# A change to a kernel

A Trainium2 kernel in Tile for eight cores. Each change is traced through the code before it is run; then its result is given, and at the end why.

## The inputs

From the reference program:

~~~python
kernel_name = 'mk_conv_preact_d2_conv_nchw768_ffd36f'
def setup_float32(seed: int = 0):
    np.random.seed(seed)
    _w = jnp.asarray
    def _rec_inputs():
        import jax
        import jax.numpy as jnp
        _gk = jax.random.key(0)
        x = -0.0001538 + 1 * jax.random.normal(jax.random.fold_in(_gk, 1), (8, 768, 32, 32), jnp.float32)
        return x
    x = _rec_inputs()
    def _L0_conv_setup():
        import jax, jax.numpy as jnp
        import numpy as np
        NUM_HEADS = 12
        key = jax.random.key(0)
        k1, k2, k3 = jax.random.split(key, 3)
        B, C, H, W = (8, 768, 32, 32)
        x = jax.random.normal(k1, (B, C, H, W), dtype=jnp.float32)
        W_qkv = jax.random.normal(k2, (3 * C, C), dtype=jnp.float32) * C ** (-0.5)
        W_proj = jax.random.normal(k3, (C, C), dtype=jnp.float32) * C ** (-0.5)
        b_proj = jnp.zeros((C,), dtype=jnp.float32)
        return {'x': x, 'W_qkv': W_qkv, 'W_proj': W_proj, 'b_proj': b_proj}
    _L0_conv_all = _L0_conv_setup()
    _L0_conv_in = {k: v for k, v in _L0_conv_all.items() if k in ('W_qkv', 'W_proj', 'b_proj', )}
    del _L0_conv_all
    def _L1_conv_setup():
        import jax, jax.numpy as jnp
        import numpy as np
        K = 7
        PAD = K // 2
        EPS = 1e-12
        def _offsets():
            offs = []
            offs += [(i, i) for i in range(K)]
            offs += [(i, K // 2) for i in range(K)]
            offs += [(i, K - 1 - i) for i in range(K)]
            offs += [(K // 2, i) for i in range(K)]
            return offs
        key = jax.random.key(0)
        k1, k2, k3 = jax.random.split(key, 3)
        B, C, H, W = (8, 768, 64, 64)
        OUT_C = 768
        feature = jax.random.normal(k1, (B, C, H, W), dtype=jnp.float32)
        conv_w = jax.random.normal(k2, (OUT_C, C + 4 * K), dtype=jnp.float32) * 0.02
        conv_b = jax.random.normal(k3, (OUT_C,), dtype=jnp.float32) * 0.02
        return {'feature': feature, 'conv_w': conv_w, 'conv_b': conv_b}
    _L1_conv_all = _L1_conv_setup()
    _L1_conv_in = {k: v for k, v in _L1_conv_all.items() if k in ('conv_w', 'conv_b', )}
    del _L1_conv_all
    return {
        "x": x,
        "L0_conv_W_qkv": _L0_conv_in["W_qkv"],
        "L0_conv_W_proj": _L0_conv_in["W_proj"],
        "L0_conv_b_proj": _L0_conv_in["b_proj"],
        "L1_conv_conv_w": _L1_conv_in["conv_w"],
        "L1_conv_conv_b": _L1_conv_in["conv_b"],
    }
def setup_inputs():
    return {k: jnp.asarray(v).astype(jnp.bfloat16) for k, v in setup_float32(0).items()}
~~~

## The kernel

This version passes the check below.

~~~python
import numpy as np
from contextlib import ExitStack
from functools import partial as F
from concourse import bass, mybir
from concourse.libnrt import PhysicalAddress, logical_to_physical_core_id, get_dma_mask_from_physical
FP32 = mybir.dt.float32
BF16 = mybir.dt.bfloat16
I32 = mybir.dt.int32
AF = mybir.ActivationFunctionType
ALU = mybir.AluOpType
AX = mybir.AxisListType
POOL = mybir.EngineType.Pool
SP = mybir.EngineType.SP
P = 128
T = 6
N = 1024
HN = 512
STRIDES = (33, 32, 31, 1)
def input_shard_spec():
    return {"x": (("core_a", "core_b"), None, None, None)}
def _const_tables():
    blk = np.zeros((P, P), np.float32)
    for g in range(32):
        blk[4 * g:4 * g + 4, 4 * g:4 * g + 4] = 0.25
    offs = [(i, i) for i in range(7)] + [(i, 3) for i in range(7)] + [(i, 6 - i) for i in range(7)] + [(3, i) for i in range(7)]
    mask = np.zeros((N, 28), np.float32)
    for k, (r, c) in enumerate(offs):
        for y in range(32):
            for z in range(32):
                if 0 <= y + r - 3 < 32 and 0 <= z + c - 3 < 32:
                    mask[32 * y + z, k] = 1.0
    return np.concatenate([blk, blk * (2.0 / 3.0)], 1).astype(np.float32), np.ascontiguousarray(mask.reshape(2, 4, P, 28).transpose(0, 2, 1, 3))
def kernel(tc, ins, outs):
    nc = tc.nc
    x_d = ins["x"]
    wq_d = ins["L0_conv_W_qkv"]
    wp_d = ins["L0_conv_W_proj"]
    bp_d = ins["L0_conv_b_proj"]
    wc_d = ins["L1_conv_conv_w"]
    bc_d = ins["L1_conv_conv_b"]
    out = outs[0]
    blk_np, mask_np = _const_tables()
    ident_d = nc.inline_tensor(np.eye(P, dtype=np.float32), name="ident_tab")
    blk_d = nc.inline_tensor(blk_np, name="blk_tab")
    mask_d = nc.inline_tensor(mask_np, name="mask_tab")
    gd = [nc.dram_tensor(f"g_band{ph}", [P, 4, 328], BF16) for ph in range(2)]
    rd = [nc.dram_tensor(f"rn_row{ph}", [1, 776], BF16) for ph in range(2)]
    with ExitStack() as ctx:
        const = ctx.enter_context(tc.sbuf_pool(name="const", bufs=1))
        big = ctx.enter_context(tc.sbuf_pool(name="big", bufs=1))
        wrk = ctx.enter_context(tc.sbuf_pool(name="wrk", bufs=2))
        ear_ctx = ctx.enter_context(ExitStack())
        ear = ear_ctx.enter_context(tc.sbuf_pool(name="ear", bufs=1))
        s_sp = nc.sync.partition_id() % 2
        s_act = nc.scalar.partition_id() % 2
        xts = [ear.tile([P, T, N], BF16, name=f"xt{ph}") for ph in range(2)]
        def load_x(ph, engs):
            xv = x_d[ph].rearrange("(p t) h w -> p t (h w)", t=T)
            for t in range(0, T, 2):
                for half in range(2):
                    eng, s = engs[half]
                    off = s * HN if half == 0 else HN - s * HN
                    eng.dma_start(out=xts[ph][:, t:t + 2, HN * half:HN * half + HN], in_=xv[:, t:t + 2, bass.ds(off, HN)])
        load_x(0, [(nc.sync, s_sp), (nc.scalar, s_act)])
        ident = const.tile([P, P], BF16, name="ident")
        nc.gpsimd.dma_start(out=ident[:], in_=ident_d[:, :])
        blk = const.tile([P, 2, P], FP32, name="blk")
        nc.gpsimd.dma_start(out=blk[:].rearrange("p a b -> p (a b)"), in_=blk_d[:, :])
        wraws = []
        def load_wr(hp):
            for w in range(2):
                wr = ear.tile([P, 768], BF16, name=f"wr{hp}_{w}", tag="wr", bufs=4)
                nc.sync.dma_start(out=wr[:], in_=wq_d[bass.ds(s_sp * 384 + (768 * (1 + w) + 128 * hp), 128), :])
                wraws.append(wr)
        load_wr(0)
        load_wr(1)
        wpr = ear.tile([P, T, 768], BF16, name="wpr", tag="wraw")
        wpv = wp_d.rearrange("(p t) c -> p t c", t=T)
        nc.sync.dma_start(out=wpr[:, :, 0:384], in_=wpv[:, :, bass.ds(s_sp * 384, 384)])
        nc.sync.dma_start(out=wpr[:, :, 384:768], in_=wpv[:, :, bass.ds(384 - s_sp * 384, 384)])
        load_x(1, [(nc.sync, s_sp), (nc.sync, s_sp)])
        bpr = const.tile([P, T], FP32, name="bpr")
        nc.gpsimd.dma_start(out=bpr[:], in_=bp_d.rearrange("(p t) -> p t", t=T))
        bcr = const.tile([P, T], FP32, name="bcr")
        nc.gpsimd.dma_start(out=bcr[:], in_=bc_d.rearrange("(p t) -> p t", t=T))
        maskt = const.tile([P, 4, 28], FP32, name="maskt")
        nc.sync.dma_start(out=maskt[:].rearrange("p j k -> p (j k)"),
                          in_=mask_d[bass.ds(s_sp, 1), :, :, :].rearrange("o p j k -> (o p) (j k)"))
        ones = const.tile([P, 8], BF16, name="ones")
        nc.vector.memset(ones[:], 1.0)
        for ph in range(2):
            nc.gpsimd.dma_start(out=rd[ph][0:1, 0:8], in_=ones[0:1, :])
        Or = [[ear.tile([P, 4, P], BF16, name=f"Or{ph}_{hp}") for hp in range(3)] for ph in range(2)]
        hl = [big.tile([P, 2, T, 96], BF16, name=f"hl{ph}") for ph in range(2)]
        ed = [big.tile([P, 2, T, 96], BF16, name=f"ed{ph}") for ph in range(2)]
        str_ = [const.tile([P, 2], FP32, name=f"str{ph}") for ph in range(2)]
        Gb = [big.tile([P, 4, 328], BF16, name=f"Gb{ph}") for ph in range(2)]
        for ph in range(2):
            nc.gpsimd.memset(Gb[ph][:, :, 0:4], 0.0)
            nc.gpsimd.memset(Gb[ph][:, :, 324:328], 0.0)
        psW = ctx.enter_context(tc.psum_pool(name="psW", bufs=2))
        ps_ctx = ctx.enter_context(ExitStack())
        psA = ps_ctx.enter_context(tc.psum_pool(name="psA", bufs=2))
        psB = ps_ctx.enter_context(tc.psum_pool(name="psB", bufs=1))
        def rsqrt(v, shape, name):
            y = wrk.tile(shape, FP32, name=f"{name}_y", tag=f"rq_y{shape[1]}")
            h = wrk.tile(shape, I32, name=f"{name}_h", tag=f"rq_h{shape[1]}")
            q = wrk.tile(shape, FP32, name=f"{name}_q", tag=f"rq_q{shape[1]}")
            nc.vector.tensor_scalar(out=h[:], in0=v.bitcast(I32), scalar1=1, scalar2=None, op0=ALU.logical_shift_right)
            nc.vector.tensor_scalar(out=y[:].bitcast(I32), in0=h[:], scalar1=-1.0, scalar2=float(0x5f3759df), op0=ALU.mult, op1=ALU.add)
            for _ in range(3):
                nc.vector.tensor_mul(q[:], y[:], y[:])
                nc.vector.scalar_tensor_tensor(out=q[:], in0=q[:], scalar=-0.5, in1=v, op0=ALU.mult, op1=ALU.mult)
                nc.vector.scalar_tensor_tensor(out=y[:], in0=q[:], scalar=1.5, in1=y[:], op0=ALU.add, op1=ALU.mult)
            return y
        def group_affine(st, name):
            ps = psW.tile([P, 2], FP32, name=f"{name}_ps", tag="w")
            nc.tensor.matmul(ps[:], lhsT=blk[:, 0, :], rhs=st[:], start=True, stop=True)
            mv = wrk.tile([P, 2], FP32, name=f"{name}_mv", tag="ga0")
            nc.vector.tensor_copy(mv[:], ps[:])
            var = wrk.tile([P, 1], FP32, name=f"{name}_var", tag="ga1")
            nc.vector.tensor_mul(var[:], mv[:, 0:1], mv[:, 0:1])
            nc.vector.tensor_sub(var[:], mv[:, 1:2], var[:])
            nc.vector.tensor_scalar(out=var[:], in0=var[:], scalar1=0.0, scalar2=1e-5, op0=ALU.max, op1=ALU.add)
            rstd = rsqrt(var[:], [P, 1], name)
            nmr = wrk.tile([P, 1], FP32, name=f"{name}_nmr", tag="ga4")
            nc.vector.tensor_scalar(out=nmr[:], in0=mv[:, 0:1], scalar1=rstd[:], scalar2=-1.0, op0=ALU.mult, op1=ALU.mult)
            return rstd, nmr
        epst = const.tile([P, 1], FP32, name="epst")
        nc.vector.memset(epst[:], 1e-5)
        def group_affine_act(terms, name):
            ps = psW.tile([P, 2], FP32, name=f"{name}_ps", tag="w")
            for i, (w, st) in enumerate(terms):
                nc.tensor.matmul(ps[:], lhsT=blk[:, w, :], rhs=st, start=(i == 0), stop=(i == len(terms) - 1))
            mv = wrk.tile([P, 2], FP32, name=f"{name}_mv", tag="ga0")
            nc.vector.tensor_copy(mv[:], ps[:])
            nv = wrk.tile([P, 1], FP32, name=f"{name}_nv", tag="ga1")
            nc.vector.scalar_tensor_tensor(out=nv[:], in0=mv[:, 0:1], scalar=mv[:, 0:1], in1=mv[:, 1:2], op0=ALU.mult, op1=ALU.subtract)
            nc.vector.tensor_scalar(out=nv[:], in0=nv[:], scalar1=0.0, scalar2=None, op0=ALU.min)
            std = wrk.tile([P, 1], FP32, name=f"{name}_sd", tag="ga2")
            nc.scalar.activation(std[:], nv[:], AF.Sqrt, bias=epst[:], scale=-1.0)
            rstd = wrk.tile([P, 1], FP32, name=f"{name}_rstd", tag="ga3")
            nc.vector.reciprocal(rstd[:], std[:])
            nmr = wrk.tile([P, 1], FP32, name=f"{name}_nmr", tag="ga4")
            nc.vector.tensor_scalar(out=nmr[:], in0=mv[:, 0:1], scalar1=rstd[:], scalar2=-1.0, op0=ALU.mult, op1=ALU.mult)
            return rstd, nmr
        def gate(inst):
            if anchor:
                tc.add_manual_dep(inst.ins, anchor[-1].ins.name, mybir.DependencyInfo(mybir.DependencyClass.NoSync, mybir.DependencyReason.DATA), reason="keep behind")
        anchor = []
        bst1 = [const.tile([P, 12, 6], FP32, name=f"bst1_{ph}") for ph in range(2)]
        xns = {}
        gn1 = {}
        def gn1_stat(ph, t):
            for h in range(2):
                b = nc.vector.bn_stats(out=bst1[ph][:, 2 * t + h, :], in_=xts[ph][:, t, HN * h:HN * h + HN])
                gate(b)
        def mean_e2(bst, name):
            mv = wrk.tile([P, 2], FP32, name=f"{name}_m", tag="me0")
            nc.vector.bn_aggr(out=mv[:], in_=bst)
            st = wrk.tile([P, 2], FP32, name=f"{name}_s", tag="me1")
            nc.vector.tensor_copy(st[:, 0:1], mv[:, 0:1])
            nc.vector.scalar_tensor_tensor(out=st[:, 1:2], in0=mv[:, 0:1], scalar=mv[:, 0:1], in1=mv[:, 1:2], op0=ALU.mult, op1=ALU.add)
            return st
        def gn1_affine(ph):
            gn1[ph] = group_affine(mean_e2(bst1[ph][:], "g1b"), f"gn1_{ph}")
        def gn1_first():
            accs = const.tile([P, 4, 2], FP32, name="accs")
            acts = [(1, 0), (1, 1), (3, 0), (5, 1)]
            k = 0
            for t in range(T):
                for h in range(2):
                    sl = slice(HN * h, HN * h + HN)
                    if (t, h) in acts:
                        i = acts.index((t, h))
                        junk = wrk.tile([P, HN], BF16, name="junk", tag="junk")
                        nc.scalar.activation(junk[:], xts[0][:, t, sl], AF.Identity, scale=1.0 / 6144.0, accum_out=accs[:, i, 0:1])
                        junk = wrk.tile([P, HN], BF16, name="junk", tag="junk")
                        nc.scalar.activation(junk[:], xts[0][:, t, sl], AF.Square, scale=6144.0 ** -0.5, accum_out=accs[:, i, 1:2])
                    else:
                        nc.vector.bn_stats(out=bst1[0][:, k, :], in_=xts[0][:, t, sl])
                        k += 1
            st8 = mean_e2(bst1[0][:, 0:8, :], "g1a")
            gn1[0] = group_affine_act([(0, accs[:, i, :]) for i in range(4)] + [(1, st8[:])], "gn1_0")
        def gn1_apply(ph, half):
            if half == 0:
                xns[ph] = ear.tile([P, T, N], BF16, name=f"xn{ph}", tag="xn")
            rstd, nmr = gn1[ph]
            sl = slice(HN * half, HN * half + HN)
            for t in range(T):
                if ph == 0 and t >= 4:
                    nc.scalar.activation(xns[ph][:, t, sl], xts[ph][:, t, sl], AF.Identity, bias=nmr[:], scale=rstd[:])
                else:
                    nc.vector.tensor_scalar(out=xns[ph][:, t, sl], in0=xts[ph][:, t, sl], scalar1=rstd[:], scalar2=nmr[:], op0=ALU.mult, op1=ALU.add)
        wkv = [ear.tile([P, T, 256], BF16, name=f"wkv{hp}") for hp in range(3)]
        def kv_transpose(hp, w, copy=nc.vector.tensor_copy):
            wrv = wraws[2 * hp + w][:].rearrange("p (c t) -> p t c", t=T)
            ps = psW.tile([P, T, 128], BF16, name="wt_ps", tag="w")
            for t in range(T):
                nc.tensor.transpose(ps[:, t, :], wrv[:, t, :], ident[:])
            copy(wkv[hp][:, :, 128 * w:128 * w + 128], ps[:])
        wpT = ear.tile([P, 6, T, 128], BF16, name="wpT")
        wcT = big.tile([P, T, T, 128], BF16, name="wcT")
        wkT = big.tile([28, T, 128], BF16, name="wkT")
        def p_transpose(j):
            ps = psW.tile([P, T, 128], BF16, name="wt_ps", tag="w")
            for to in range(T):
                nc.tensor.transpose(ps[:, to, :], wpr[:, to, 128 * j:128 * j + 128], ident[:])
            nc.vector.tensor_copy(wpT[:, j, :, :], ps[:])
        wcr_box = []
        def load_wc():
            wcr = ear.tile([P, T, 796], BF16, name="wcr", tag="wraw")
            nc.sync.dma_start(out=wcr[:], in_=wc_d.rearrange("(p t) c -> p t c", t=T))
            wcr_box.append(wcr)
        def c_transpose(to):
            wcr = wcr_box[0]
            wv = wcr[:, to, 0:768].rearrange("p (c t) -> p t c", t=T)
            ps = psW.tile([P, T, 128], BF16, name="wt_ps", tag="w")
            for t in range(T):
                nc.tensor.transpose(ps[:, t, :], wv[:, t, :], ident[:])
            nc.vector.tensor_copy(wcT[:, to, :, :], ps[:])
        def k_transpose():
            wcr = wcr_box[0]
            ps = psW.tile([28, T, 128], BF16, name="wk_ps", tag="w")
            for to in range(T):
                nc.tensor.transpose(ps[:, to, :], wcr[:, to, 768:796], ident[:])
            nc.vector.tensor_copy(wkT[:], ps[:])
        aT = [ear.tile([P, 6, HN], BF16, name=f"aT{ph}") for ph in range(2)]
        x1 = [big.tile([P, T, HN], BF16, name=f"x1_{ph}") for ph in range(2)]
        x1a = ear.tile([P, T, HN], BF16, name="x1a")
        SC = 0.125 / (63.0 * 63.0)
        bsts, vsbs, stats, abs_, Os = {}, {}, {}, {}, {}
        def qkv_unit(ph, hp, j2):
            if j2 == 0:
                bsts[ph, hp] = wrk.tile([P, 8, 4, 6], FP32, name="bst", tag="bst")
                vsbs[ph, hp] = ear.tile([P, 8, 2, 65], BF16, name="vsb", tag="vsb", bufs=2)
                nc.vector.memset(vsbs[ph, hp][:, :, :, 64:65], 1.0)
            bst = bsts[ph, hp]
            ps = psW.tile([P, 2, 256], FP32, name="qkv_ps", tag="w")
            for jj in range(2):
                j = 2 * j2 + jj
                for t in range(T):
                    nc.tensor.matmul(ps[:, jj, :], lhsT=xns[ph][:, t, 128 * j:128 * j + 128], rhs=wkv[hp][:, t, :], start=(t == 0), stop=(t == T - 1))
            for jj in range(2):
                j = 2 * j2 + jj
                for q in range(4):
                    nc.vector.bn_stats(out=bst[:, j, q, :], in_=ps[:, jj, 64 * q:64 * q + 64])
            if (ph, hp) == (0, 0):
                nc.scalar.copy(vsbs[ph, hp][:, 2 * j2:2 * j2 + 2, :, 0:64], ps[:, :, 128:256].rearrange("p j (h d) -> p j h d", h=2))
            else:
                anchor.append(nc.vector.tensor_copy(
                    vsbs[ph, hp][:, 2 * j2:2 * j2 + 2, :, 0:64],
                    ps[:, :, 128:256].rearrange("p j (h d) -> p j h d", h=2)))
        def var_unit(ph, hp):
            bst = bsts[ph, hp]
            dif = wrk.tile([P, 8, 4], FP32, name="dif", tag="dif")
            nc.vector.tensor_sub(dif[:], bst[:, :, :, 1], bst[:, :, :, 4])
            nc.vector.tensor_mul(dif[:], dif[:], dif[:])
            s2 = wrk.tile([P, 8, 4], FP32, name="s2", tag="s2")
            nc.vector.tensor_add(s2[:], bst[:, :, :, 2], bst[:, :, :, 5])
            m2 = wrk.tile([P, 8, 4], FP32, name="m2", tag="m2")
            nc.vector.scalar_tensor_tensor(out=m2[:], in0=dif[:], scalar=16.0, in1=s2[:], op0=ALU.mult, op1=ALU.add)
            bm = wrk.tile([P, 2], FP32, name="bm", tag="bm")
            nc.vector.reduce_max(bm[:], m2[:, :, 0:2].rearrange("p j h -> p h j"), axis=AX.X)
            bg = wrk.tile([P, 2], FP32, name="bg", tag="bg")
            nc.gpsimd.partition_all_reduce(bg[:], bm[:], P, bass.bass_isa.ReduceOp.max)
            av = wrk.tile([P, 8, 2], BF16, name="av", tag="av")
            nc.vector.tensor_copy(av[:], m2[:, :, 2:4])
            bsc = wrk.tile([P, 2, 8], FP32, name="bsc", tag="bsc")
            for h in range(2):
                nc.vector.tensor_scalar(out=bsc[:, h, :], in0=m2[:, :, h], scalar1=bg[:, h:h + 1], scalar2=SC, op0=ALU.subtract, op1=ALU.mult)
            stats[ph, hp] = (bsc, av)
        def ab_unit(ph, hp, h):
            _, av = stats[ph, hp]
            ab = psA.tile([P, N], FP32, name="ab")
            for j in range(8):
                nc.tensor.matmul(ab[:, 128 * j:128 * j + 128], lhsT=av[:, j, h:h + 1].to_broadcast([P, P]), rhs=ident[:], start=True, stop=True)
            abs_[ph, hp, h] = ab
        def own_T(ph, hp):
            ps = psW.tile([P, HN], BF16, name="aT_ps", tag="w")
            for j in range(4):
                nc.tensor.transpose(ps[:, 128 * j:128 * j + 128], Os[ph, hp][:, j, :], ident[:])
            nc.vector.tensor_copy(aT[ph][:, hp, :], ps[:])
        def recv_T(ph, hp):
            ps = psW.tile([P, HN], BF16, name="aT_ps", tag="w")
            for j in range(4):
                nc.tensor.transpose(ps[:, 128 * j:128 * j + 128], Or[ph][hp][:, j, :], ident[:])
            nc.vector.tensor_copy(aT[ph][:, 3 + hp, :], ps[:])
        def spread(bg, left):
            n = -(-len(bg) // left)
            for _ in range(n):
                bg.pop(0)()
        def attn(ph, hp, bg):
            bsc, _ = stats[ph, hp]
            O = ear.tile([P, 8, 128], BF16, name="O", tag="O", bufs=2)
            Os[ph, hp] = O
            for h in range(2):
                ab = abs_[ph, hp, h]
                acc = psB.tile([P, 2, 512], FP32, name="acc")
                for t in range(8):
                    E = wrk.tile([P, N], BF16, name="E", tag="E", bufs=6)
                    nc.scalar.activation(E[:], ab[:], AF.Exp, scale=bsc[:, h, t:t + 1])
                    for j in range(8):
                        c0 = 65 * (j % 4)
                        nc.tensor.matmul(acc[:, j // 4, c0:c0 + 65], lhsT=E[:, 128 * j:128 * j + 128], rhs=vsbs[ph, hp][:, t, h, :],
                                         start=(t == 0 and j % 4 == 0), stop=(t == 7), skip_group_check=True)
                    if bg:
                        spread(bg, 16 - 8 * h - t)
                accv = acc[:, :, 0:260].rearrange("p b (j d) -> p b j d", d=65)
                rc = wrk.tile([P, 2, 4, 1], FP32, name="rc", tag="rc")
                nc.vector.reciprocal(rc[:], accv[:, :, :, 64:65])
                for b in (1, 0):
                    nc.vector.tensor_mul(O[:, 4 * b:4 * b + 4, 64 * h:64 * h + 64], accv[:, b, :, 0:64], rc[:, b].to_broadcast([P, 4, 64]))
        def proj_mm(pool, tag, ph, chunks, to):
            ps = pool.tile([P, HN], FP32, name="pj_ps", tag=tag)
            for i, ch in enumerate(chunks):
                nc.tensor.matmul(ps[:], lhsT=wpT[:, ch, to, :], rhs=aT[ph][:, ch, :], start=(i == 0), stop=(i == len(chunks) - 1))
            return ps
        bst2 = const.tile([P, T, 6], FP32, name="bst2")
        def proj_a(to):
            ps = proj_mm(psW, "w", 0, range(6), to)
            nc.vector.scalar_tensor_tensor(out=x1[0][:, to, :], in0=ps[:], scalar=bpr[:, to:to + 1], in1=xts[0][:, to, 0:HN], op0=ALU.add, op1=ALU.add)
            nc.vector.bn_stats(out=bst2[:, to, :], in_=x1[0][:, to, :])
        def proj_b1(to):
            ps = proj_mm(psW, "w", 1, (0, 1, 3, 4), to)
            nc.vector.scalar_tensor_tensor(out=x1a[:, to, :], in0=ps[:], scalar=bpr[:, to:to + 1], in1=xts[1][:, to, 0:HN], op0=ALU.add, op1=ALU.add)
        sum1 = const.tile([P, T], FP32, name="sum1")
        sq1 = const.tile([P, T], FP32, name="sq1")
        def proj_b2(pool, tag, to):
            ps = proj_mm(pool, tag, 1, (2, 5), to)
            nc.vector.scalar_tensor_tensor(out=x1[1][:, to, :], in0=ps[:], scalar=0.0, in1=x1a[:, to, :], op0=ALU.add, op1=ALU.add,
                                           accum_out=sum1[:, to:to + 1])
            junk = wrk.tile([P, HN], BF16, name="junk", tag="junk")
            nc.scalar.activation(junk[:], x1[1][:, to, :], AF.Square, accum_out=sq1[:, to:to + 1])
        fp = [big.tile([P, T, 22, 32], BF16, name=f"fp{ph}") for ph in range(2)]
        st2 = [const.tile([P, 2], FP32, name=f"st2_{ph}") for ph in range(2)]
        corr = [big.tile([28, HN], BF16, name=f"corr{ph}") for ph in range(2)]
        ot = [big.tile([P, T, HN], BF16, name=f"ot{ph}") for ph in range(2)]
        gn2, Ss, Rss = {}, {}, {}
        def half_stats(ph):
            if ph == 0:
                st = mean_e2(bst2[:], "g2a")
                nc.vector.tensor_scalar(out=st2[0][:], in0=st[:], scalar1=0.5, scalar2=None, op0=ALU.mult)
            else:
                nc.vector.reduce_sum(st2[1][:, 0:1], sum1[:], axis=AX.X)
                nc.vector.reduce_sum(st2[1][:, 1:2], sq1[:], axis=AX.X)
                nc.vector.tensor_scalar(out=st2[1][:], in0=st2[1][:], scalar1=1.0 / 6144.0, scalar2=None, op0=ALU.mult)
        def gn2_affine(ph):
            if ph == 1:
                gn2[ph] = group_affine_act([(0, st2[ph][:]), (0, str_[ph][:])], "gn2_1")
                return
            st = wrk.tile([P, 2], FP32, name="st2t")
            nc.vector.tensor_add(st[:], st2[ph][:], str_[ph][:])
            gn2[ph] = group_affine(st, f"gn2_{ph}")
        def f_apply(ph, t):
            rstd, nmr = gn2[ph]
            nc.vector.tensor_scalar(out=fp[ph][:, t, 3:19, :], in0=x1[ph][:, t, :].rearrange("p (h w) -> p h w", w=32), scalar1=rstd[:], scalar2=nmr[:], op0=ALU.mult, op1=ALU.add)
        def f_halo(ph, side):
            rstd, nmr = gn2[ph]
            r0 = 0 if side == 0 else 19
            nc.vector.tensor_scalar(out=fp[ph][:, :, r0:r0 + 3, :], in0=hl[ph][:, side, :, :].rearrange("p t (h w) -> p t h w", w=32), scalar1=rstd[:], scalar2=nmr[:], op0=ALU.mult, op1=ALU.add)
        def gram(pool, tag, ph, j):
            ps = pool.tile([P, 320], FP32, name="g_ps", tag=tag)
            for t in range(T):
                nc.tensor.matmul(ps[:], lhsT=fp[ph][:, t, 3 + 4 * j:7 + 4 * j, :].rearrange("p h w -> p (h w)"),
                                 rhs=fp[ph][:, t, 4 * j:4 * j + 10, :].rearrange("p h w -> p (h w)"), start=(t == 0), stop=(t == T - 1))
            nc.vector.tensor_copy(Gb[ph][:, j, 4:324], ps[:])
        def skew(ph):
            eng = nc.scalar if ph == 1 else nc.sync
            eng.dma_start(out=gd[ph][:, :, :], in_=Gb[ph][:])
            S = big.tile([P, 4, 199], BF16, name=f"S{ph}")
            eng.dma_start(out=S[:], in_=bass.AP(gd[ph], 1, [[4 * 328 + 1, P], [328, 4], [1, 199]]))
            Ss[ph] = S
        sqs = {}
        def square(ph, t):
            f2 = fp[ph][:, t, :, :].rearrange("p h w -> p (h w)")
            if ph == 0:
                sq = ear.tile([P, 704], BF16, name="sqf", tag="sqf", bufs=T)
                nc.vector.tensor_mul(sq[:], f2, f2)
                sqs[ph, t] = sq[:]
            else:
                sq = wrk.tile([P, N], BF16, name="sqe", tag="E", bufs=6)
                nc.scalar.activation(sq[:, 0:704], f2, AF.Square)
                sqs[ph, t] = sq[:, 0:704]
        def norms(ph):
            ps = psW.tile([P, 8], FP32, name="n_ps", tag="w")
            for q in range(6):
                m = min(128, 704 - 128 * q)
                for t in range(T):
                    nc.tensor.matmul(ps[0:m, q:q + 1], lhsT=sqs[ph, t][:, 128 * q:128 * q + m], rhs=ones[:, 0:1],
                                     start=(q == 0 and t == 0), stop=(t == T - 1), skip_group_check=True)
            ss = wrk.tile([P, 6], FP32, name="ss", tag="ss")
            nc.vector.memset(ss[:], 1.0)
            nc.vector.tensor_scalar(out=ss[:, 0:5], in0=ps[:, 0:5], scalar1=1e-24, scalar2=None, op0=ALU.max)
            nc.vector.tensor_scalar(out=ss[0:64, 5:6], in0=ps[0:64, 5:6], scalar1=1e-24, scalar2=None, op0=ALU.max)
            rnb = wrk.tile([P, 6], BF16, name="rnb", tag="rnb")
            if ph == 1:
                sd = wrk.tile([P, 6], FP32, name="sd", tag="sd")
                nc.scalar.activation(sd[:], ss[:], AF.Sqrt)
                with nc.allow_low_precision("bf16 norms"):
                    nc.vector.reciprocal(rnb[:], sd[:])
            else:
                rn = rsqrt(ss[:], [P, 6], "rn")
                nc.vector.tensor_copy(rnb[:], rn[:])
            eng = nc.scalar if ph == 1 else nc.sync
            eng.dma_start(out=rd[ph][0, 3:771].rearrange("(q p) -> p q", p=P), in_=rnb[:])
            R = big.tile([P, 4, 199], BF16, name=f"R{ph}")
            eng.dma_start(out=R[:], in_=bass.AP(rd[ph], 0, [[1, P], [128, 4], [1, 199]]))
            M = wrk.tile([P, 4, 28], FP32, name="M", tag="M")
            nc.vector.tensor_mul(M[:], maskt[:], R[:, :, 99:100].to_broadcast([P, 4, 28]))
            Rss[ph] = (R, M)
        def corr_unit(ph):
            S, (R, M) = Ss[ph], Rss[ph]
            C = wrk.tile([P, 4, 28], FP32, name="C", tag="C")
            for fi, st in enumerate(STRIDES):
                s0 = 99 - 3 * st
                sl = slice(s0, s0 + 6 * st + 1, st)
                nc.vector.tensor_mul(C[:, :, 7 * fi:7 * fi + 7], S[:, :, sl], R[:, :, sl])
            Cb = wrk.tile([P, 4, 28], BF16, name="Cb", tag="Cb")
            nc.vector.tensor_mul(Cb[:], C[:], M[:])
            ps = psW.tile([28, HN], BF16, name="ct_ps", tag="w")
            for j in range(4):
                nc.tensor.transpose(ps[:, 128 * j:128 * j + 128], Cb[:, j, :], ident[:])
            nc.vector.tensor_copy(corr[ph][:], ps[:])
        cvs = {}
        def conv_main(pool, tag, ph, to):
            ps = pool.tile([P, HN], FP32, name="cv_ps", tag=tag)
            for t in range(T):
                nc.tensor.matmul(ps[:], lhsT=wcT[:, to, t, :], rhs=fp[ph][:, t, 3:19, :].rearrange("p h w -> p (h w)"), start=(t == 0), stop=False)
            cvs[ph, to] = ps
        def conv_end(ph, to):
            ps = cvs[ph, to]
            nc.tensor.matmul(ps[:], lhsT=wkT[:, to, :], rhs=corr[ph][:], start=False, stop=True)
            nc.vector.scalar_tensor_tensor(out=ot[ph][:, to, :], in0=ps[:], scalar=bcr[:, to:to + 1], in1=x1[ph][:, to, :], op0=ALU.add, op1=ALU.add)
        def conv_a(to):
            conv_main(psW, "w", 0, to)
            conv_end(0, to)
        def arm_info(arm):
            rank = arm.logical % 8
            base = arm.logical - rank
            return rank, [logical_to_physical_core_id(base + r, arm.node_id_4) for r in range(8)]
        ov = out.rearrange("b (p t) h w -> p t b (h w)", t=T)
        rbd = [nc.dram_tensor(f"gather{c}", [7, P, 3, HN], BF16) for c in range(2)]
        with tc.collective(replica_groups=[list(range(8))], alternate_barrier_sems=True, sems=12,
                           shared_outs=[t[:] for t in Or[0] + Or[1] + hl + str_] + [r[:, :, :, :] for r in rbd]) as cc:
            def gather_a(c):
                ts = slice(3 * c, 3 * c + 3)
                for arm in tc.SwitchCoreId([POOL, SP], n=128):
                    rank, phys = arm_info(arm)
                    root = phys[0]
                    if rank == 0:
                        cc.wait_entry_barrier(synchronizes=[r[:, :, :, :] for r in rbd])
                        tot = sum(bin(get_dma_mask_from_physical(phys[r], root)).count("1") for r in range(1, 8))
                        nc.sync.dma_start(out=ov[:, ts, 0, 0:HN], in_=ot[0][:, ts, :])
                        cc.wait_inc(cc.sems[10 + c], tot, acquire=[rbd[c][:, :, :, :]])
                        for t in range(3):
                            rv = rbd[c][:, :, t, :].rearrange("r p n -> p r n")
                            nc.sync.dma_start(out=ov[:, 3 * c + t, 0:8:2, HN:2 * HN], in_=rv[:, 0:7:2, :])
                            nc.sync.dma_start(out=ov[:, 3 * c + t, 2:8:2, 0:HN], in_=rv[:, 1:7:2, :])
                    else:
                        pa = PhysicalAddress.from_phys(root)
                        mask = get_dma_mask_from_physical(arm.pa.phys, root)
                        cc.remote_dma(rbd[c][rank - 1], ot[0][:, ts, :], remote_sem=cc.sems[10 + c], pid=pa.pnc, routing_id=pa.rid, dma_engine_mask=mask)
            def send_pair(moves):
                for arm in tc.SwitchCoreId([POOL], n=128):
                    rank, phys = arm_info(arm)
                    peer = phys[rank ^ 1]
                    pa = PhysicalAddress.from_phys(peer)
                    mask = get_dma_mask_from_physical(arm.pa.phys, peer)
                    for dst, src, k in moves:
                        cc.remote_dma(dst, src, remote_sem=cc.sems[k], pid=pa.pnc, routing_id=pa.rid, dma_engine_mask=mask)
            def send_O(ph, hp):
                k = 3 * ph + hp
                send_pair([(Or[ph][hp][:], Os[ph, hp][:, 4:8, :], k)])
                cc.wait_inc(cc.sems[k], 16, acquire=[Or[ph][hp][:]])
            def send_edges(ph):
                half_stats(ph)
                nc.vector.tensor_copy(ed[ph][:, 0], x1[ph][:, :, HN - 96:HN])
                nc.vector.tensor_copy(ed[ph][:, 1], x1[ph][:, :, 0:96])
                send_pair([(str_[ph][:], st2[ph][:], 8 + ph), (hl[ph][:], ed[ph][:], 6 + ph)])
                cc.wait_inc(cc.sems[8 + ph], 16, acquire=[str_[ph][:]])
                cc.wait_inc(cc.sems[6 + ph], 16, acquire=[hl[ph][:]])
            kv_transpose(0, 0, nc.scalar.copy)
            kv_transpose(0, 1, nc.scalar.copy)
            gn1_first()
            gn1_apply(0, 0)
            gn1_apply(0, 1)
            for j2 in range(4):
                qkv_unit(0, 0, j2)
            var_unit(0, 0)
            ab_unit(0, 0, 0)
            kv_transpose(1, 0)
            kv_transpose(1, 1)
            def nxt(ph, hp):
                return [F(qkv_unit, ph, hp, j2) for j2 in range(4)] + [F(var_unit, ph, hp), F(ab_unit, ph, hp, 0)]
            attn(0, 0, [F(ab_unit, 0, 0, 1), F(load_wr, 2)] + nxt(0, 1)
                 + [F(kv_transpose, 2, 0), F(kv_transpose, 2, 1)] + [F(p_transpose, j) for j in range(5)])
            attn(0, 1, [F(ab_unit, 0, 1, 1), F(send_O, 0, 0), F(own_T, 0, 0)] + nxt(0, 2)
                 + [F(gn1_stat, 1, t) for t in range(T)] + [F(gn1_affine, 1), F(p_transpose, 5), load_wc])
            attn(0, 2, [F(ab_unit, 0, 2, 1), F(gn1_apply, 1, 0), F(send_O, 0, 1), F(own_T, 0, 1), F(gn1_apply, 1, 1)] + nxt(1, 0)
                 + [F(c_transpose, to) for to in range(5)])
            attn(1, 0, [F(ab_unit, 1, 0, 1), F(send_O, 0, 2), F(own_T, 0, 2)] + nxt(1, 1)
                 + [F(recv_T, 0, 0), F(recv_T, 0, 1), F(recv_T, 0, 2)] + [F(proj_a, to) for to in range(T)] + [F(send_edges, 0)])
            attn(1, 1, [F(ab_unit, 1, 1, 1), F(send_O, 1, 0), F(own_T, 1, 0)] + nxt(1, 2)
                 + [F(gn2_affine, 0), F(f_halo, 0, 0), F(f_halo, 0, 1)]
                 + [x for t in range(T) for x in (F(f_apply, 0, t), F(square, 0, t))]
                 + [F(c_transpose, 5), k_transpose] + [F(gram, psW, "w", 0, j) for j in range(4)] + [F(skew, 0), F(norms, 0)])
            attn(1, 2, [F(ab_unit, 1, 2, 1), F(send_O, 1, 1), F(own_T, 1, 1), F(corr_unit, 0)]
                 + [F(conv_a, to) for to in range(3)] + [F(gather_a, 0), F(recv_T, 1, 0), F(recv_T, 1, 1)]
                 + [F(proj_b1, to) for to in range(T)])
            send_O(1, 2)
            own_T(1, 2)
            warm = wrk.tile([P, 1], FP32, name="warm", tag="warm")
            nc.scalar.activation(warm[:], epst[:], AF.Sqrt)
            ps_ctx.close()
            psC = ctx.enter_context(tc.psum_pool(name="psC", bufs=6, reuse_waits="tile"))
            recv_T(1, 2)
            for to in range(T):
                proj_b2(psC, "c", to)
            send_edges(1)
            for to in range(3, 6):
                conv_a(to)
            gather_a(1)
            gn2_affine(1)
            for t in range(T):
                f_apply(1, t)
                if t == 2:
                    f_halo(1, 0)
                    f_halo(1, 1)
            for t in range(T):
                square(1, t)
        ear_ctx.close()
        late = ctx.enter_context(tc.sbuf_pool(name="late", bufs=1, reuse_waits="tile"))
        NCH = 3
        TC = T // NCH
        rb = late.tile([P, NCH, 7, TC, HN], BF16, name="rb")
        with tc.collective(replica_groups=[list(range(8))], alternate_barrier_sems=True, sems=NCH, shared_outs=[rb[:]]) as cc:
            def gather_b(chunks):
                for arm in tc.SwitchCoreId([POOL, SP], n=128):
                    rank, phys = arm_info(arm)
                    root = phys[0]
                    if rank == 0:
                        cc.wait_entry_barrier(synchronizes=[rb[:]])
                        tot = sum(bin(get_dma_mask_from_physical(phys[r], root)).count("1") for r in range(1, 8))
                        for c in chunks:
                            ts = slice(TC * c, TC * c + TC)
                            nc.sync.dma_start(out=ov[:, ts, 1, 0:HN], in_=ot[1][:, ts, :])
                            cc.wait_inc(cc.sems[c], tot, acquire=[rb[:, c]])
                            for t in range(TC):
                                nc.sync.dma_start(out=ov[:, TC * c + t, 1:8:2, HN:2 * HN], in_=rb[:, c, 0:7:2, t, :])
                                nc.sync.dma_start(out=ov[:, TC * c + t, 3:8:2, 0:HN], in_=rb[:, c, 1:7:2, t, :])
                    else:
                        pa = PhysicalAddress.from_phys(root)
                        mask = get_dma_mask_from_physical(arm.pa.phys, root)
                        for c in chunks:
                            ts = slice(TC * c, TC * c + TC)
                            cc.remote_dma(rb[:, c, rank - 1], ot[1][:, ts, :], remote_sem=cc.sems[c], pid=pa.pnc, routing_id=pa.rid, dma_engine_mask=mask)
            for j in range(4):
                gram(psC, "c", 1, j)
            norms(1)
            skew(1)
            for to in range(T):
                conv_main(psC, "c", 1, to)
            corr_unit(1)
            for to in range(T):
                conv_end(1, to)
            gather_b(range(NCH))
~~~

## The check

Each version is built for the chip and then run in the instruction-level simulator with its race detector on. The run must end, and the outputs must be finite and agree with the reference within bounds. A version can fail by a data race, a semaphore race, a deadlock, NaN or inf, wrong values, a read of memory that it has not written, or a refusal by the build. The simulator fills memory that was never written with NaN and refuses most reads of bytes that still belong to an earlier tile. Tile gives a tile its slot at its first write; tiles of one tag take their slots in the order in which the code first writes them, while other ready work may be reordered; a deadlock over slots is found when the kernel is built.

## Change 1, to the kernel above

~~~diff
--- before.py
+++ after.py
@@ -233,7 +233,7 @@
         def qkv_unit(ph, hp, j2):
             if j2 == 0:
                 bsts[ph, hp] = wrk.tile([P, 8, 4, 6], FP32, name="bst", tag="bst")
-                vsbs[ph, hp] = ear.tile([P, 8, 2, 65], BF16, name="vsb", tag="vsb", bufs=2)
+                vsbs[ph, hp] = ear.tile([P, 8, 2, 65], BF16, name="vsb", tag="vsb", bufs=3)
                 nc.vector.memset(vsbs[ph, hp][:, :, :, 64:65], 1.0)
             bst = bsts[ph, hp]
             ps = psW.tile([P, 2, 256], FP32, name="qkv_ps", tag="w")
@@ -298,19 +298,21 @@
                 ab = abs_[ph, hp, h]
                 acc = psB.tile([P, 2, 512], FP32, name="acc")
                 for t in range(8):
-                    E = wrk.tile([P, N], BF16, name="E", tag="E", bufs=6)
-                    nc.scalar.activation(E[:], ab[:], AF.Exp, scale=bsc[:, h, t:t + 1])
-                    for j in range(8):
-                        c0 = 65 * (j % 4)
-                        nc.tensor.matmul(acc[:, j // 4, c0:c0 + 65], lhsT=E[:, 128 * j:128 * j + 128], rhs=vsbs[ph, hp][:, t, h, :],
-                                         start=(t == 0 and j % 4 == 0), stop=(t == 7), skip_group_check=True)
+                    with tc.high_priority():
+                        E = wrk.tile([P, N], BF16, name="E", tag="E", bufs=6)
+                        nc.scalar.activation(E[:], ab[:], AF.Exp, scale=bsc[:, h, t:t + 1])
+                        for j in range(8):
+                            c0 = 65 * (j % 4)
+                            nc.tensor.matmul(acc[:, j // 4, c0:c0 + 65], lhsT=E[:, 128 * j:128 * j + 128], rhs=vsbs[ph, hp][:, t, h, :],
+                                             start=(t == 0 and j % 4 == 0), stop=(t == 7), skip_group_check=True)
                     if bg:
                         spread(bg, 16 - 8 * h - t)
-                accv = acc[:, :, 0:260].rearrange("p b (j d) -> p b j d", d=65)
-                rc = wrk.tile([P, 2, 4, 1], FP32, name="rc", tag="rc")
-                nc.vector.reciprocal(rc[:], accv[:, :, :, 64:65])
-                for b in (1, 0):
-                    nc.vector.tensor_mul(O[:, 4 * b:4 * b + 4, 64 * h:64 * h + 64], accv[:, b, :, 0:64], rc[:, b].to_broadcast([P, 4, 64]))
+                with tc.high_priority():
+                    accv = acc[:, :, 0:260].rearrange("p b (j d) -> p b j d", d=65)
+                    rc = wrk.tile([P, 2, 4, 1], FP32, name="rc", tag="rc")
+                    nc.vector.reciprocal(rc[:], accv[:, :, :, 64:65])
+                    for b in (1, 0):
+                        nc.vector.tensor_mul(O[:, 4 * b:4 * b + 4, 64 * h:64 * h + 64], accv[:, b, :, 0:64], rc[:, b].to_broadcast([P, 4, 64]))
         def proj_mm(pool, tag, ph, chunks, to):
             ps = pool.tile([P, HN], FP32, name="pj_ps", tag=tag)
             for i, ch in enumerate(chunks):
@@ -375,7 +377,7 @@
         def square(ph, t):
             f2 = fp[ph][:, t, :, :].rearrange("p h w -> p (h w)")
             if ph == 0:
-                sq = ear.tile([P, 704], BF16, name="sqf", tag="sqf", bufs=T)
+                sq = ear.tile([P, 704], BF16, name="sqf", tag="sqf", bufs=4)
                 nc.vector.tensor_mul(sq[:], f2, f2)
                 sqs[ph, t] = sq[:]
             else:
@@ -491,23 +493,26 @@
             ab_unit(0, 0, 0)
             kv_transpose(1, 0)
             kv_transpose(1, 1)
-            def nxt(ph, hp):
-                return [F(qkv_unit, ph, hp, j2) for j2 in range(4)] + [F(var_unit, ph, hp), F(ab_unit, ph, hp, 0)]
-            attn(0, 0, [F(ab_unit, 0, 0, 1), F(load_wr, 2)] + nxt(0, 1)
-                 + [F(kv_transpose, 2, 0), F(kv_transpose, 2, 1)] + [F(p_transpose, j) for j in range(5)])
-            attn(0, 1, [F(ab_unit, 0, 1, 1), F(send_O, 0, 0), F(own_T, 0, 0)] + nxt(0, 2)
-                 + [F(gn1_stat, 1, t) for t in range(T)] + [F(gn1_affine, 1), F(p_transpose, 5), load_wc])
-            attn(0, 2, [F(ab_unit, 0, 2, 1), F(gn1_apply, 1, 0), F(send_O, 0, 1), F(own_T, 0, 1), F(gn1_apply, 1, 1)] + nxt(1, 0)
-                 + [F(c_transpose, to) for to in range(5)])
-            attn(1, 0, [F(ab_unit, 1, 0, 1), F(send_O, 0, 2), F(own_T, 0, 2)] + nxt(1, 1)
-                 + [F(recv_T, 0, 0), F(recv_T, 0, 1), F(recv_T, 0, 2)] + [F(proj_a, to) for to in range(T)] + [F(send_edges, 0)])
-            attn(1, 1, [F(ab_unit, 1, 1, 1), F(send_O, 1, 0), F(own_T, 1, 0)] + nxt(1, 2)
+            def kv(ph, hp, js=range(4)):
+                return [F(qkv_unit, ph, hp, j2) for j2 in js]
+            def ready(ph, hp):
+                return [F(var_unit, ph, hp), F(ab_unit, ph, hp, 0)]
+            attn(0, 0, [F(ab_unit, 0, 0, 1), F(load_wr, 2)] + kv(0, 1) + ready(0, 1)
+                 + [F(kv_transpose, 2, 0), F(kv_transpose, 2, 1)] + [F(gn1_stat, 1, t) for t in range(3)]
+                 + [F(p_transpose, j) for j in range(6)] + [load_wc])
+            attn(0, 1, [F(ab_unit, 0, 1, 1), F(send_O, 0, 0), F(own_T, 0, 0)] + kv(0, 2) + [F(gn1_stat, 1, t) for t in range(3, 6)]
+                 + [F(gn1_affine, 1)] + ready(0, 2) + [F(gn1_apply, 1, 0), F(gn1_apply, 1, 1)] + [F(c_transpose, 0)] + kv(1, 0, range(2)))
+            attn(0, 2, [F(ab_unit, 0, 2, 1), F(send_O, 0, 1), F(own_T, 0, 1)] + kv(1, 0, range(2, 4)) + ready(1, 0)
+                 + kv(1, 1) + [F(c_transpose, to) for to in range(1, 5)])
+            attn(1, 0, [F(ab_unit, 1, 0, 1), F(send_O, 0, 2), F(own_T, 0, 2)] + ready(1, 1)
+                 + [F(recv_T, 0, 0), F(recv_T, 0, 1), F(recv_T, 0, 2)] + [F(proj_a, to) for to in range(T)])
+            attn(1, 1, [F(ab_unit, 1, 1, 1), F(send_edges, 0), F(send_O, 1, 0), F(own_T, 1, 0)] + kv(1, 2) + ready(1, 2)
                  + [F(gn2_affine, 0), F(f_halo, 0, 0), F(f_halo, 0, 1)]
                  + [x for t in range(T) for x in (F(f_apply, 0, t), F(square, 0, t))]
                  + [F(c_transpose, 5), k_transpose] + [F(gram, psW, "w", 0, j) for j in range(4)] + [F(skew, 0), F(norms, 0)])
             attn(1, 2, [F(ab_unit, 1, 2, 1), F(send_O, 1, 1), F(own_T, 1, 1), F(corr_unit, 0)]
-                 + [F(conv_a, to) for to in range(3)] + [F(gather_a, 0), F(recv_T, 1, 0), F(recv_T, 1, 1)]
-                 + [F(proj_b1, to) for to in range(T)])
+                 + [F(recv_T, 1, 0), F(recv_T, 1, 1)]
+                 + [F(proj_b1, to) for to in range(T)] + [F(conv_a, to) for to in range(3)])
             send_O(1, 2)
             own_T(1, 2)
             warm = wrk.tile([P, 1], FP32, name="warm", tag="warm")
@@ -518,6 +523,7 @@
             for to in range(T):
                 proj_b2(psC, "c", to)
             send_edges(1)
+            gather_a(0)
             for to in range(3, 6):
                 conv_a(to)
             gather_a(1)
~~~

### Trace

1. The hunks, in the diff's order.
   - `qkv_unit`: tag `vsb` in pool `ear` goes from 2 to 3 slots.
   - `attn`: the `E` write, the Exp, the eight matmuls into `acc`, and the reciprocal and multiplies into `O` sit inside `tc.high_priority()`.
   - `square`: for ph 0, tag `sqf` goes from `bufs=T` (6) to `bufs=4`.
   - Background lists: `nxt` is split into `kv` and `ready`. `gn1_stat`, `p_transpose(5)`, `load_wc`, `gn1_apply(1, …)`, `c_transpose(0)`, `kv(1,0)` and `kv(1,1)` move earlier. `send_edges(0)` moves to the start of `attn(1, 1)`. The convs come after `proj_b1`.
   - `gather_a(0)` moves behind `send_edges(1)`.

2. Space for `vsb` and `sqf`. One `vsb` is 8·2·65·2 = 2080 bytes per partition, so one more slot adds 2080. Two `sqf` slots of 704·2 = 1408 bytes give back 2816. The pool `ear` shrinks by 736 bytes, so no space refusal arises here.

3. Does `vsb` with 3 slots hold what is live? Order of first writes: (0,0), (0,1), (0,2), (1,0), (1,1), (1,2).
   - (1,0) starts in `attn(0, 1)` and takes the slot of (0,0), whose last reader is in `attn(0, 0)`.
   - (1,1) is written in `attn(0, 2)` and takes the slot of (0,1), last read in `attn(0, 1)`. Live then are (0,2), (1,0), (1,1): three.
   - (1,2) is written in `attn(1, 1)`; (0,2) is finished.
   Each slot's earlier readers stand before the new writer in the code, so the rotation moves.

4. Does the priority block change a dependency? The Exp still reads `ab` and `bsc`, the matmuls read `E` and `vsb`, and `acc` has one slot whose next writer waits for the multiplies. Priority picks among ready work; tile accesses still carry their edges. `E` keeps 6 slots, and each is released by eight matmuls that directly follow its Exp. The operands are the same ones on the same engines.

5. The moved preparation of ph 1. `xn` has one slot. `gn1_apply(1, 0)` now stands in `attn(0, 1)` after `kv(0, 2)`, the last reader of `xn0`, so its slot is obtainable. `gn1_affine(1)` follows both groups of `gn1_stat`, t = 0..2 and 3..5, so all 12 rows of `bst1[1]` are written. The `gate` edge points at an `anchor` made by `kv(0,1)` earlier in the list. `wraw` has one slot: `load_wc` follows all six `p_transpose` calls, the only readers of `wpr`, and `c_transpose(0)` comes in the following `attn`.

6. The `bst` tag takes the pool's 2 slots. (1,0) is opened in `attn(0, 1)` after `ready(0, 2)`; (1,1) is opened in `attn(0, 2)` after `ready(1, 0)` and read by `ready(1, 1)` in `attn(1, 0)`. At most two are open. The two `ab` slots still advance in the order h = 0, h = 1, next h = 0. This closes.

7. `square(0, t)` with four slots. The lines are `sq = ear.tile([P, 704], BF16, name="sqf", tag="sqf", bufs=4)`, `nc.vector.tensor_mul(sq[:], f2, f2)` and `sqs[ph, t] = sq[:]`. The list in `attn(1, 1)` runs `f_apply(0, t)`, `square(0, t)` for t = 0..5, then `c_transpose(5)`, `k_transpose`, four `gram`, `skew` and finally `norms(0)`.
   - t = 0, 1, 2, 3 take slots 0, 1, 2, 3.
   - t = 4 needs a fifth slot. Which access frees one? Only `norms` reads `sqs[0, t]`; there is no other reader and no copy.

8. The reads in `norms(0)`: `for q in range(6)` outside, `for t in range(T)` inside, each matmul with `lhsT=sqs[ph, t][:, 128 * q:128 * q + m]`.
   - First trips: q = 0 reads tiles 0, 1, 2, 3, then at t = 4 reads tile 4, then tile 5.
   - Middle trip: q = 3 reads columns 384..511 of tile 0 again, then tiles 1..5.
   - Last trip: q = 5, m = 64, columns 640..703 of tile 0, then 1..5.
   Tile 0 is therefore last read at (q=5, t=0), which is matmul 31 of 36. Tile 4 is first read at (q=0, t=4), matmul 5.

9. Could the tensor queue run matmul 31 before matmul 5 and so free tile 0? All 36 write one PSUM tile `ps`, in one bank, and the first carries the start flag for the bank. The Trainium skill's TensorE page states that matmuls start and complete in program order, with only weight loads pulled ahead. On the scheduler's side the different columns might in principle be reordered, so a second test is useful: can any order of q groups free a slot? Every group q needs all six tiles for its own accumulation. Freeing one tile requires its reads in all six groups. Reading tiles 0..3 in every q first would mean interleaving the accumulation groups against their written order in one bank; such an order is not what the code lists. As written, group q = 0 must finish with tiles 4 and 5.

10. The cycle. The `tensor_mul` writing tile 4 waits for a slot, that is for the release of one of tiles 0..3. That release depends on all accessors, the earliest complete set ending at matmul 31. Matmul 31 comes after matmul 5. Matmul 5 reads tile 4 and waits for that `tensor_mul`. With six slots nothing waited. The priority blocks cannot break it, since priority only picks among ready work. ph 1 uses `E` with 6 slots and holds exactly six, which is sufficient.

11. Remaining places. `send_edges(0)` now follows all six `proj_a` and precedes `gn2_affine(0)`, so `str_[0]` and `hl[0]` are acquired before reading. `gather_a(0)` reads `ot[0]` chunks 0..2, written by `conv_a(0..2)` in `attn(1, 2)`, earlier. Its semaphore 10 is separate from 11 and from the pair semaphores 0..9.

12. Forecast. The moves of data and the sends close. The `sqf` tag needs six tiles alive together and has four slots, so the fifth square and the norm matmuls wait on each other on every schedule. This should surface as a slot deadlock when the kernel is built, before any simulated value exists.

Verdict before the run: it deadlocks (chance of passing: 3 in 100).

### Result

The version deadlocked.

~~~text
concourse.bass_interp.DeadlockException: Deadlock detected!
Tile sqf_2928 (needed by I-2929, InstTensorTensor from kernel.py::381) is waiting for a slot of tag 'sqf' (without tag= or offset=, a tile's tag is its name) of pool 'ear' (bufs=4); all of that tag's slots are held by sqf_2871, sqf_2884, sqf_2902, sqf_2915.
If the tiles on a line above must be live at the same time, raise bufs= for their tag or give some of them another tag.
Core 0, ins I-2942, InstTensorTensor from kernel.py::381 deadlocked waiting for instruction I-2929, InstTensorTensor from kernel.py::381 to start in instruction I-2942
Core 0, ins I-3039, InstMatmult from kernel.py::392 deadlocked waiting for instruction I-2929, InstTensorTensor from kernel.py::381 to complete in instruction I-3039
Core 0, ins I-3040, InstMatmult from kernel.py::392 deadlocked waiting for instruction I-2942, InstTensorTensor from kernel.py::381 to complete in instruction I-3040
Core 0, ins I-3040, InstMatmult from kernel.py::392 deadlocked waiting for instruction I-3039, InstMatmult from kernel.py::392 to start in instruction I-3040
Core 0, ins I-3041, InstMatmult from kernel.py::392 deadlocked waiting for instruction I-3040, InstMatmult from kernel.py::392 to start in instruction I-3041
Core 0, ins I-3044, InstMatmult from kernel.py::392 deadlocked waiting for instruction I-3043, InstMat
~~~

## Trying a fix

Steps 7 to 10 found it: sqf_2928 is tile 4, written by I-2929; sqf_2871, sqf_2884, sqf_2902 and sqf_2915 are tiles 0 to 3. I-2942 is square 5; matmuls I-3039 and I-3040 need tiles 4 and 5. All six must coexist; the idle xn slot can hold them.

~~~diff
--- before.py
+++ after.py
@@ -378,7 +378,9 @@
             f2 = fp[ph][:, t, :, :].rearrange("p h w -> p (h w)")
             if ph == 0:
-                sq = ear.tile([P, 704], BF16, name="sqf", tag="sqf", bufs=4)
-                nc.vector.tensor_mul(sq[:], f2, f2)
-                sqs[ph, t] = sq[:]
+                if t == 0:
+                    sqs[ph] = ear.tile([P, T, 704], BF16, name="sqf", tag="xn")
+                sq = sqs[ph][:, t, :]
+                nc.vector.tensor_mul(sq, f2, f2)
+                sqs[ph, t] = sq
             else:
                 sq = wrk.tile([P, N], BF16, name="sqe", tag="E", bufs=6)
~~~

One tile of 6·704·2 = 8448 bytes holds all six squares and fits the 12288-byte xn slot, so no square waits for norms. The last readers of xn1 are in kv(1, 2), listed before square(0, 0), so the slot is obtainable. Space falls by four sqf slots, 5632 bytes, and the third vsb slot stays. The risk left is a fault in the reordered lists that the deadlock hid; the slot rotations recounted there close. Chance of passing: 86 in 100.

The patched version passed the check.

The run confirms that one six-square tile in the `xn` slot removes the slot wait and that the reordered lists raise no failure in the simulator; the patched version was not run on a chip. The patch cures the fault for the check. It replaces the hunk in `square` and keeps the change's other hunks. It gives up an overlap: the squares wait for the last `kv(1, 2)` reads of `xn1`. Restoring `bufs=T` would also give each square its own slot; with the third `vsb` slot it takes 2080 bytes per partition more than the kernel above.

## Why change 1 failed

The deciding rule is in the message and the language's slot model: a slot is free only after all accesses to its tile, so tiles that live together need as many slots. Before the change `bufs=T` protected these lines, with one slot for each of the six squares that `norms(0)` reads in every `q`.

On a chip. The build stops while the instructions are being ordered, so no program exists and nothing reaches a chip.

The trace in hindsight. Steps 7, 8 and 10 decided it. Step 5 has the gate edge point at "an `anchor` made by `kv(0,1)`" for both groups of `gn1_stat`; that holds for t = 0..2, while `anchor[-1]` for t = 3..5 comes from `kv(0,2)`. The patched version moves the squares into the `xn` slot and passes, so the third `vsb` slot, the priority blocks, the earlier `xn` and `wraw` writes and the moved sends raised no failure in the simulator.

To carry over. When a change lowers `bufs` on a tag whose tiles are written in one loop and read in a later one, count the tiles that must be written before the first tile's last read can run and compare that count with the slots.
